# A change to a kernel

A Trainium2 kernel in Tile. Each change is traced through the code before it is run; then its result is given, and at the end why.

## The inputs

From the reference program:

~~~python
kernel_name = 'mk_xattn_ffn_d1_seqx_r4_3297f5'
~~~

The reference program's inputs, by name, type and shape:

~~~text
x: float32 [32, 256, 256]
ctx_1024: float32 [32, 77, 256]
L0_xattn_Wq: float32 [256, 256]
L0_xattn_bq: float32 [256]
L0_xattn_Wk: float32 [256, 256]
L0_xattn_bk: float32 [256]
L0_xattn_Wv: float32 [256, 256]
L0_xattn_bv: float32 [256]
L0_xattn_Wo: float32 [256, 256]
L0_xattn_bo: float32 [256]
L0_ffn_w1_w: float32 [1024, 256]
L0_ffn_w1_s: float32 [1024]
L0_ffn_w2_w: float32 [1024, 256]
L0_ffn_w2_s: float32 [1024]
L0_ffn_h1_w: float32 [1024, 1024]
L0_ffn_h1_s: float32 [1024]
L0_ffn_h2_w: float32 [1024, 1024]
L0_ffn_h2_s: float32 [1024]
L0_ffn_w3_w: float32 [256, 1024]
L0_ffn_w3_s: float32 [256]
~~~

## The kernel

This version passes the check below.

~~~python
import numpy as np
from contextlib import ExitStack
import concourse.bass as bass
import concourse.tile as tile
from concourse import mybir
from concourse.masks import make_identity
from concourse._compat import with_exitstack
F32 = mybir.dt.float32
F32R = mybir.dt.float32r
AF = mybir.ActivationFunctionType
ALU = mybir.AluOpType
AX = mybir.AxisListType
PSUM = bass.MemoryType.PSUM
DRAM = bass.MemoryType.DRAM
B, T, D, NKEY, H, HD, DH = 32, 256, 256, 77, 8, 32, 1024
P = 128
KT = B * NKEY
GB = 4
NG = GB * NKEY
HK = H * NKEY
HG = HK // 2
NC = 5
EPS = 1e-5
SCALE = 1.0 / float(np.sqrt(HD))
S1, S2, SH1, SH2, BQ, BK, BV = 0, 8, 16, 24, 32, 34, 36
PAIRS = [(0, 0), (1, 0), (2, 0), (2, 1), (3, 1), (4, 1)]
def value_pieces():
    out = []
    for h in range(H):
        at, end = h * NKEY, (h + 1) * NKEY
        while at < end:
            c = at // P
            n = min(end, (c + 1) * P) - at
            out.append((PAIRS.index((c, h // 4)), at - c * P, n, h, at - h * NKEY))
            at += n
    return out
def f32(ap):
    return ap.bitcast(F32)
@with_exitstack
def xattn_ffn(ctx: ExitStack, tc: tile.TileContext, x, yT, wqT, wkT, wvT, woT,
              w1T, w2T, h1T, h2T, w3T, vecs, rows, mask, out):
    nc = tc.nc
    const = ctx.enter_context(tc.tile_pool(name="const", bufs=1))
    dram = ctx.enter_context(tc.tile_pool(name="dram", bufs=1, space=DRAM))
    psf = ctx.enter_context(tc.tile_pool(name="psf", bufs=4, space=PSUM))
    psa = ctx.enter_context(tc.tile_pool(name="psa", bufs=2, space=PSUM))
    psb = ctx.enter_context(tc.tile_pool(name="psb", bufs=1, space=PSUM))
    ident = const.tile([P, P], F32, name="ident")
    make_identity(nc, ident)
    vec = const.tile([P, 38], F32, name="vec")
    nc.sync.dma_start(vec, vecs)
    row = const.tile([P, 2, D], F32, name="row")
    nc.sync.dma_start(row, rows.rearrange("p (a d) -> p a d", a=2))
    msk = const.tile([P, NKEY], F32, name="msk")
    nc.sync.dma_start(msk, mask)
    nhalf = const.tile([P, 2], F32, name="nhalf")
    nc.gpsimd.memset(nhalf, -0.5)
    kd = dram.tile([P, 4, KT], F32, name="kd")
    vd = dram.tile([NKEY, B, 2, D], F32, name="vd")
    def split_weight(pool, stage, src, name):
        st = stage.tile([P, 2, D], F32, name=f"st_{name}", tag="stw")
        nc.sync.dma_start(st, src.rearrange("(k p) n -> p k n", p=P))
        w = pool.tile([P, 2, 2, D], F32R, name=name)
        nc.scalar.copy(w[:, 0], st)
        nc.vector.tensor_sub(w[:, 1], st, f32(w[:, 0]))
        return w
    with tc.tile_pool(name="kvw", bufs=1) as kvw, tc.tile_pool(name="kv", bufs=2) as kv, tc.tile_pool(name="wst", bufs=2) as wst:
        wq = split_weight(const, wst, wqT, "wq")
        wo = split_weight(const, wst, woT, "wo")
        wk = split_weight(kvw, wst, wkT, "wk")
        wv = split_weight(kvw, wst, wvT, "wv")
        for q in range(B // GB):
            y = kv.tile([P, 2, NG], F32, tag="y", name=f"y{q}")
            nc.sync.dma_start(y, yT[:, q * NG:(q + 1) * NG].rearrange("(k p) n -> p k n", p=P))
            yr = kv.tile([P, 2, 2, NG], F32R, tag="yr", name=f"yr{q}")
            nc.scalar.copy(yr[:, 0], y)
            nc.vector.tensor_sub(yr[:, 1], y, f32(yr[:, 0]))
            kr = kv.tile([P, 2, 2, NG], F32R, tag="kr", name=f"kr{q}")
            for g in range(2):
                pk = psa.tile([P, 512], F32, tag="a", name=f"pk{q}_{g}")
                n = 0
                for k in range(2):
                    for (a, b) in ((0, 0), (0, 1), (1, 0)):
                        nc.tensor.matmul(pk[:, :NG], lhsT=wk[:, a, k, g * P:(g + 1) * P], rhs=yr[:, b, k],
                                         start=n == 0, stop=n == 5)
                        n += 1
                bk = vec[:, BK + g:BK + g + 1]
                nc.scalar.activation(kr[:, g, 0], pk[:, :NG], AF.Identity, bias=bk)
                nc.vector.scalar_tensor_tensor(kr[:, g, 1], pk[:, :NG], bk, f32(kr[:, g, 0]), ALU.add, ALU.subtract)
            nc.sync.dma_start(kd[:, :, q * NG:(q + 1) * NG], f32(kr.rearrange("p g s n -> p (g s) n")))
            vr = kv.tile([NKEY, GB, 2, D], F32R, tag="vr", name=f"vr{q}")
            for i in range(GB):
                pv = psf.tile([P, 512], F32, tag="f", name=f"pv{q}_{i}")
                n = 0
                for k in range(2):
                    for (a, b) in ((0, 0), (0, 1), (1, 0)):
                        nc.tensor.matmul(pv[:NKEY, :D], lhsT=yr[:, a, k, i * NKEY:(i + 1) * NKEY], rhs=wv[:, b, k],
                                         start=n == 0, stop=n == 5)
                        n += 1
                nc.scalar.copy(vr[:, i, 0], pv[:NKEY, :D])
                nc.vector.tensor_sub(vr[:, i, 1], pv[:NKEY, :D], f32(vr[:, i, 0]))
            nc.sync.dma_start(vd[:, q * GB:(q + 1) * GB], f32(vr))
    wf = {}
    for name, src, kk, n in (("w1", w1T, 2, DH), ("w2", w2T, 2, DH), ("h1", h1T, 8, DH), ("h2", h2T, 8, DH), ("w3", w3T, 8, D)):
        w = const.tile([P, kk, n], F32R, name=name)
        step = max(1, 1024 // n)
        for k in range(0, kk, step):
            nc.gpsimd.dma_start(w[:, k:k + step], src[k * P:(k + step) * P].rearrange("(k p) n -> p k n", p=P))
        wf[name] = w
    NB = 1
    kbs = [const.tile([P, 2, 2, 4, NKEY], F32R, name=f"kb{i}") for i in range(NB)]
    vbs = [const.tile([P, 6, 2, P], F32R, name=f"vb{i}") for i in range(NB)]
    pbs = [const.tile([P, NC * P], F32, name=f"pb{i}") for i in range(2)]
    for t in kbs + vbs:
        nc.gpsimd.memset(f32(t), 0.0)
    for t in pbs:
        nc.gpsimd.memset(t[:, HK:], 0.0)
    w1p = ctx.enter_context(tc.tile_pool(name="work1", bufs=1))
    w2p = ctx.enter_context(tc.tile_pool(name="work2", bufs=2))
    w3p = ctx.enter_context(tc.tile_pool(name="work3", bufs=3))
    def load(b):
        kb, vb = kbs[b % NB], vbs[b % NB]
        xt = w2p.tile([P, 2, D], F32, tag="x", name=f"x{b}")
        nc.sync.dma_start(xt, x[b * T:(b + 1) * T].rearrange("(t p) d -> p t d", p=P))
        for j in range(4):
            r = slice(j * HD, (j + 1) * HD)
            nc.sync.dma_start(f32(kb[r, :, :, j].rearrange("p g s n -> p (g s) n")), kd[r, :, b * NKEY:(b + 1) * NKEY])
        for (p, r0, n, h, k0) in value_pieces():
            nc.sync.dma_start(f32(vb[r0:r0 + n, p, :, (h % 4) * HD:(h % 4 + 1) * HD]), vd[k0:k0 + n, b, :, h * HD:(h + 1) * HD])
        return xt, kb, vb
    def layernorm_T(src, b, what):
        st = w2p.tile([P, 2, 6], F32, tag="st", name=f"st{what}{b}")
        mv = w2p.tile([P, 2, 2], F32, tag="mv", name=f"mv{what}{b}")
        for t in range(2):
            nc.vector.bn_stats(st[:, t], src[:, t])
        for t in range(2):
            nc.vector.bn_aggr(mv[:, t], st[:, t])
        ve = w2p.tile([P, 2], F32, tag="ve", name=f"ve{what}{b}")
        nc.vector.tensor_scalar_add(ve, mv[:, :, 1], EPS)
        rs = w2p.tile([P, 2], F32, tag="rs", name=f"rs{what}{b}")
        nc.gpsimd.tensor_tensor(rs, ve, nhalf, ALU.pow)
        xn = w1p.tile([P, 2, D], F32, tag="xn", name=f"xn{what}{b}")
        for t in range(2):
            nc.vector.tensor_scalar(xn[:, t], src[:, t], mv[:, t, 0:1], rs[:, t:t + 1], ALU.subtract, ALU.mult)
        yield
        ps = psa.tile([P, 2, T], F32, tag="a", name=f"pt{what}{b}")
        for k in range(2):
            for t in range(2):
                nc.tensor.transpose(ps[:, k, t * P:(t + 1) * P], xn[:, t, k * P:(k + 1) * P], ident)
        xr = w1p.tile([P, 2, 2, T], F32R, tag=f"xr{what}", name=f"xr{what}{b}")
        nc.scalar.copy(xr[:, 0], ps)
        nc.vector.tensor_sub(xr[:, 1], ps, f32(xr[:, 0]))
        yield
        return xr
    def attention(b, loaded, res):
        xt, kb, vb = loaded
        xr = yield from layernorm_T(xt, b, "a")
        nc.gpsimd.tensor_tensor(xt, xt, row[:, 0:1].to_broadcast([P, 2, D]), ALU.add)
        pq = psa.tile([P, 2, T], F32, tag="a", name=f"pq{b}")
        for g in range(2):
            n = 0
            for k in range(2):
                for (a, c) in ((0, 0), (0, 1), (1, 0)):
                    nc.tensor.matmul(pq[:, g], lhsT=wq[:, a, k, g * P:(g + 1) * P], rhs=xr[:, c, k], start=n == 0, stop=n == 5)
                    n += 1
        qr = w1p.tile([P, 2, 2, T], F32R, tag="qr", name=f"qr{b}")
        for g in range(2):
            bq = vec[:, BQ + g:BQ + g + 1]
            nc.scalar.activation(qr[:, 0, g], pq[:, g], AF.Identity, bias=bq)
            nc.vector.scalar_tensor_tensor(qr[:, 1, g], pq[:, g], bq, f32(qr[:, 0, g]), ALU.add, ALU.subtract)
        yield
        pr = w1p.tile([P, 2, NC, T], F32R, tag="pr", name=f"pr{b}")
        for t in range(2):
            tt = slice(t * P, (t + 1) * P)
            pl = psb.tile([P, 2, 512], F32, tag="b", name=f"pl{b}_{t}")
            for g in range(2):
                for n, (a, c) in enumerate(((0, 0), (0, 1), (1, 0))):
                    nc.tensor.matmul(pl[:, g, :HG], lhsT=qr[:, a, g, tt], rhs=kb[:, g, c].rearrange("p h n -> p (h n)"),
                                     start=n == 0, stop=n == 2)
            lv = pl[:, :, :HG].rearrange("p g (h n) -> p g h n", n=NKEY)
            s = w2p.tile([P, H, NKEY], F32, tag="s", name=f"s{b}_{t}")
            sv = s.rearrange("p (g h) n -> p g h n", g=2)
            mx = w2p.tile([P, H], F32, tag="mx", name=f"mx{b}_{t}")
            src = lv
            if t == 0:
                for g in range(2):
                    nc.vector.tensor_add(sv[:, g], lv[:, g], msk.unsqueeze(1).to_broadcast([P, 4, NKEY]))
                src = sv
            nc.vector.tensor_reduce(mx.rearrange("p (g h) -> p g h", g=2), src, AX.X, ALU.max)
            for g in range(2):
                nc.vector.tensor_sub(sv[:, g], src[:, g], mx[:, g * 4:(g + 1) * 4].unsqueeze(2).to_broadcast([P, 4, NKEY]))
            nc.scalar.activation(s, s, AF.Exp, scale=SCALE)
            sm = w2p.tile([P, H], F32, tag="sm", name=f"sm{b}_{t}")
            nc.vector.tensor_reduce(sm, s, AX.X, ALU.add)
            nc.vector.reciprocal(sm, sm)
            pb = pbs[t]
            nc.vector.tensor_mul(pb[:, :HK].rearrange("p (h n) -> p h n", n=NKEY), s, sm.unsqueeze(2).to_broadcast([P, H, NKEY]))
            yield
            pp = psb.tile([P, 8, P], F32, tag="b", name=f"pp{b}_{t}")
            for c in range(NC):
                nc.tensor.transpose(pp[:, c], pb[:, c * P:(c + 1) * P], ident)
            nc.scalar.copy(pr[:, 0, :, tt], pp[:, :NC])
            nc.vector.tensor_sub(pr[:, 1, :, tt], pp[:, :NC], f32(pr[:, 0, :, tt]))
            yield
        pc = psa.tile([P, 2, T], F32, tag="a", name=f"pc{b}")
        for g in range(2):
            n = 0
            for p, (c, gg) in enumerate(PAIRS):
                if gg != g:
                    continue
                for (a, e) in ((0, 0), (0, 1), (1, 0)):
                    nc.tensor.matmul(pc[:, g], lhsT=vb[:, p, a], rhs=pr[:, e, c], start=n == 0, stop=n == 8)
                    n += 1
        cr = w1p.tile([P, 2, 2, T], F32R, tag="cr", name=f"cr{b}")
        for g in range(2):
            bv = vec[:, BV + g:BV + g + 1]
            nc.scalar.activation(cr[:, 0, g], pc[:, g], AF.Identity, bias=bv)
            nc.vector.scalar_tensor_tensor(cr[:, 1, g], pc[:, g], bv, f32(cr[:, 0, g]), ALU.add, ALU.subtract)
        yield
        po = psa.tile([P, 2, D], F32, tag="a", name=f"po{b}")
        for t in range(2):
            n = 0
            for g in range(2):
                for (a, c) in ((0, 0), (0, 1), (1, 0)):
                    nc.tensor.matmul(po[:, t], lhsT=cr[:, a, g, t * P:(t + 1) * P], rhs=wo[:, c, g], start=n == 0, stop=n == 5)
                    n += 1
        x1 = w2p.tile([P, 2, D], F32, tag="x1", name=f"x1_{b}")
        nc.vector.tensor_add(x1, po, xt)
        x2r = yield from layernorm_T(x1, b, "f")
        res[b] = (x1, x2r)
    def split(h, tag, b, m):
        r = w1p.tile([P, 2, 2, T], F32R, tag=tag, name=f"{tag}_{b}", bufs=1)
        nc.scalar.copy(r[:, 0], h)
        nc.vector.tensor_sub(r[:, 1], h, f32(r[:, 0]))
        return r
    def group(ps, w, m, acts, nk, at=(0, None)):
        for k in range(nk):
            if not (at[0] <= k < (nk if at[1] is None else at[1])):
                continue
            for e in range(2):
                nc.tensor.matmul(ps, lhsT=w[:, k, m * P:(m + 1) * P], rhs=acts(e, k), start=k == 0 and e == 0, stop=k == nk - 1 and e == 1)
    def hidden(b, name, w, sv, acts):
        outs = []
        prev = None
        for mm in range(4):
            ps = psf.tile([P, 2, T], F32, tag="f", name=f"p{name}{b}_{mm}")
            for i in range(2):
                group(ps[:, i], w, 2 * mm + i, acts, 8)
            h = w3p.tile([P, 2, T], F32, tag="h", name=f"h{name}{b}_{mm}")
            for i in range(2):
                m = 2 * mm + i
                nc.scalar.activation(h[:, i], ps[:, i], AF.Gelu, scale=vec[:, sv + m:sv + m + 1])
            outs.append(split(h, f"r{name}{mm}", b, mm))
            yield
        return outs
    def ffn(b, res):
        x1, x2r = res.pop(b)
        a1 = []
        for mm in range(4):
            pg = psf.tile([P, 2, T], F32, tag="f", name=f"pg{b}_{mm}")
            pu = psf.tile([P, 2, T], F32, tag="f", name=f"pu{b}_{mm}")
            for i in range(2):
                group(pg[:, i], wf["w1"], 2 * mm + i, lambda e, k: x2r[:, e, k], 2)
            for i in range(2):
                group(pu[:, i], wf["w2"], 2 * mm + i, lambda e, k: x2r[:, e, k], 2)
            sg = w2p.tile([P, 2, T], F32, tag="sg", name=f"sg{b}_{mm}")
            h = w3p.tile([P, 2, T], F32, tag="h", name=f"h0{b}_{mm}")
            for i in range(2):
                m = 2 * mm + i
                nc.scalar.activation(sg[:, i], pg[:, i], AF.Silu, scale=vec[:, S1 + m:S1 + m + 1])
                nc.vector.scalar_tensor_tensor(h[:, i], pu[:, i], vec[:, S2 + m:S2 + m + 1], sg[:, i], ALU.mult, ALU.mult)
            a1.append(split(h, f"rA{mm}", b, mm))
            yield
        a2 = yield from hidden(b, "B", wf["h1"], SH1, lambda e, k: a1[k // 2][:, e, k % 2])
        a3 = yield from hidden(b, "A", wf["h2"], SH2, lambda e, k: a2[k // 2][:, e, k % 2])
        ps = psf.tile([P, 2, D], F32, tag="f", name=f"po3{b}")
        for t in range(2):
            for k in range(8):
                for e in range(2):
                    nc.tensor.matmul(ps[:, t], lhsT=a3[k // 2][:, e, k % 2, t * P:(t + 1) * P], rhs=wf["w3"][:, k],
                                     start=k == 0 and e == 0, stop=k == 7 and e == 1)
        o = w1p.tile([P, 2, D], F32, tag="o", name=f"o{b}")
        nc.vector.tensor_mul(o, ps, row[:, 1:2].to_broadcast([P, 2, D]))
        nc.gpsimd.tensor_tensor(o, o, x1, ALU.add)
        nc.sync.dma_start(out[b * T:(b + 1) * T].rearrange("(t p) d -> p t d", p=P), o)
        yield
    res = {}
    loaded = {0: load(0)}
    for _ in attention(0, loaded.pop(0), res):
        pass
    for b in range(B):
        att = None
        if b + 1 < B:
            loaded[b + 1] = load(b + 1)
            att = attention(b + 1, loaded.pop(b + 1), res)
        for _ in ffn(b, res):
            if att is not None:
                next(att, None)
        if att is not None:
            for _ in att:
                pass
_INS = ["x", "yT", "wqT", "wkT", "wvT", "woT", "w1T", "w2T", "h1T", "h2T", "w3T", "vecs", "rows", "mask"]
def kernel(x, ctx_1024, L0_xattn_Wq, L0_xattn_bq, L0_xattn_Wk, L0_xattn_bk, L0_xattn_Wv, L0_xattn_bv,
           L0_xattn_Wo, L0_xattn_bo, L0_ffn_w1_w, L0_ffn_w1_s, L0_ffn_w2_w, L0_ffn_w2_s, L0_ffn_h1_w,
           L0_ffn_h1_s, L0_ffn_h2_w, L0_ffn_h2_s, L0_ffn_w3_w, L0_ffn_w3_s):
    import concourse.bacc as bacc
    from concourse.bass_utils import run_bass_kernel_spmd
    c = np.ascontiguousarray
    tr = lambda w: c(np.asarray(w).T)
    col = lambda v: np.asarray(v).reshape(-1, P).T
    q, j = np.arange(P)[:, None], np.arange(NKEY)[None, :]
    arrays = {
        "x": c(np.asarray(x).reshape(B * T, D)),
        "yT": tr(np.asarray(ctx_1024).reshape(KT, D)),
        "wqT": tr(L0_xattn_Wq), "wkT": tr(L0_xattn_Wk), "wvT": tr(L0_xattn_Wv), "woT": tr(L0_xattn_Wo),
        "w1T": tr(L0_ffn_w1_w), "w2T": tr(L0_ffn_w2_w), "h1T": tr(L0_ffn_h1_w), "h2T": tr(L0_ffn_h2_w), "w3T": tr(L0_ffn_w3_w),
        "vecs": c(np.concatenate([col(v) for v in (L0_ffn_w1_s, L0_ffn_w2_s, L0_ffn_h1_s, L0_ffn_h2_s,
                                                   L0_xattn_bq, L0_xattn_bk, L0_xattn_bv)], axis=1)),
        "rows": c(np.broadcast_to(np.concatenate([np.asarray(L0_xattn_bo), np.asarray(L0_ffn_w3_s)])[None], (P, 2 * D))),
        "mask": np.where(j <= q, 0.0, -1e38).astype(np.float32),
    }
    nc = bacc.Bacc("TRN2", target_bir_lowering=False, num_devices=1)
    args = [nc.dram_tensor(f"in_{n}", arrays[n].shape, mybir.dt.from_np(arrays[n].dtype), kind="ExternalInput").ap() for n in _INS]
    args.append(nc.dram_tensor("out_0", (B * T, D), F32, kind="ExternalOutput").ap())
    with tile.TileContext(nc) as tc:
        xattn_ffn(tc, *args)
    r = run_bass_kernel_spmd(nc, [{f"in_{n}": arrays[n] for n in _INS}], core_ids=[0])
    return r.results[0]["out_0"].reshape(B, T, D)
~~~

## The check

Each version is built for the chip and then run in the instruction-level simulator with its race detector on. The run must end, and the outputs must be finite and agree with the reference within bounds. A version can fail by a data race, a semaphore race, a deadlock, NaN or inf, wrong values, a read of memory that it has not written, or a refusal by the build. The simulator fills memory that was never written with NaN and refuses most reads of bytes that still belong to an earlier tile. Tile gives a tile its slot at its first write; tiles of one tag take their slots in the order in which the code first writes them, while other ready work may be reordered; a deadlock over slots is found when the kernel is built. The race detector takes semaphore waits and drains, with what follows from them, as order. Queue order serves between TensorE's matmuls and transposes, except in the row-tile case below; on another engine it does not order a compute instruction's write after an earlier compute instruction's read, whatever the distance. It also counts as data races, when nothing orders them, two engines on one PSUM bank and 32-partition quadrant, reads included; two matmuls from different row tiles of one tiling mode into one bank and quadrant; and two Pool instructions in which different Q7 cores both read or both write the same 16 partitions, the cores being counted from each operand's start partition. A wait on an engine's compute instruction covers its earlier compute instructions. Most reads of SBUF or PSUM bytes last written under another tensor's name are refused, padding included.

## Change 1, to the kernel above

~~~diff
--- before.py
+++ after.py
@@ -4,7 +4,6 @@
 import concourse.tile as tile
 from concourse import mybir
 from concourse.masks import make_identity
-from concourse._compat import with_exitstack
 F32 = mybir.dt.float32
 F32R = mybir.dt.float32r
 AF = mybir.ActivationFunctionType
@@ -20,6 +19,7 @@
 HK = H * NKEY
 HG = HK // 2
 NC = 5
+NCHECK = 22
 EPS = 1e-5
 SCALE = 1.0 / float(np.sqrt(HD))
 S1, S2, SH1, SH2, BQ, BK, BV = 0, 8, 16, 24, 32, 34, 36
@@ -36,141 +36,119 @@
     return out
 def f32(ap):
     return ap.bitcast(F32)
-@with_exitstack
-def xattn_ffn(ctx: ExitStack, tc: tile.TileContext, x, yT, wqT, wkT, wvT, woT,
-              w1T, w2T, h1T, h2T, w3T, vecs, rows, mask, out):
+def xattn_ffn(tc: tile.TileContext, x, yT, wqT, wkT, wvT, woT, w1T, w2T, h1T, h2T, w3T, vecs, rows, mask, out):
     nc = tc.nc
-    const = ctx.enter_context(tc.tile_pool(name="const", bufs=1))
-    dram = ctx.enter_context(tc.tile_pool(name="dram", bufs=1, space=DRAM))
-    psf = ctx.enter_context(tc.tile_pool(name="psf", bufs=4, space=PSUM))
-    psa = ctx.enter_context(tc.tile_pool(name="psa", bufs=2, space=PSUM))
-    psb = ctx.enter_context(tc.tile_pool(name="psb", bufs=1, space=PSUM))
+    whole = ExitStack()
+    const = whole.enter_context(tc.tile_pool(name="const", bufs=1))
+    dram = whole.enter_context(tc.tile_pool(name="dram", bufs=1, space=DRAM))
     ident = const.tile([P, P], F32, name="ident")
     make_identity(nc, ident)
     vec = const.tile([P, 38], F32, name="vec")
     nc.sync.dma_start(vec, vecs)
     row = const.tile([P, 2, D], F32, name="row")
-    nc.sync.dma_start(row, rows.rearrange("p (a d) -> p a d", a=2))
-    msk = const.tile([P, NKEY], F32, name="msk")
-    nc.sync.dma_start(msk, mask)
     nhalf = const.tile([P, 2], F32, name="nhalf")
     nc.gpsimd.memset(nhalf, -0.5)
+    ones = const.tile([P, P], F32, name="ones")
+    nc.gpsimd.memset(ones, 1.0)
+    inexact = const.tile([P, NCHECK], F32, name="inexact")
+    nc.gpsimd.memset(inexact, 0.0)
     kd = dram.tile([P, 4, KT], F32, name="kd")
     vd = dram.tile([NKEY, B, 2, D], F32, name="vd")
-    def split_weight(pool, stage, src, name):
-        st = stage.tile([P, 2, D], F32, name=f"st_{name}", tag="stw")
-        nc.sync.dma_start(st, src.rearrange("(k p) n -> p k n", p=P))
-        w = pool.tile([P, 2, 2, D], F32R, name=name)
-        nc.scalar.copy(w[:, 0], st)
-        nc.vector.tensor_sub(w[:, 1], st, f32(w[:, 0]))
-        return w
-    with tc.tile_pool(name="kvw", bufs=1) as kvw, tc.tile_pool(name="kv", bufs=2) as kv, tc.tile_pool(name="wst", bufs=2) as wst:
-        wq = split_weight(const, wst, wqT, "wq")
-        wo = split_weight(const, wst, woT, "wo")
-        wk = split_weight(kvw, wst, wkT, "wk")
-        wv = split_weight(kvw, wst, wvT, "wv")
-        for q in range(B // GB):
-            y = kv.tile([P, 2, NG], F32, tag="y", name=f"y{q}")
-            nc.sync.dma_start(y, yT[:, q * NG:(q + 1) * NG].rearrange("(k p) n -> p k n", p=P))
-            yr = kv.tile([P, 2, 2, NG], F32R, tag="yr", name=f"yr{q}")
-            nc.scalar.copy(yr[:, 0], y)
-            nc.vector.tensor_sub(yr[:, 1], y, f32(yr[:, 0]))
-            kr = kv.tile([P, 2, 2, NG], F32R, tag="kr", name=f"kr{q}")
-            for g in range(2):
-                pk = psa.tile([P, 512], F32, tag="a", name=f"pk{q}_{g}")
-                n = 0
-                for k in range(2):
-                    for (a, b) in ((0, 0), (0, 1), (1, 0)):
-                        nc.tensor.matmul(pk[:, :NG], lhsT=wk[:, a, k, g * P:(g + 1) * P], rhs=yr[:, b, k],
-                                         start=n == 0, stop=n == 5)
-                        n += 1
-                bk = vec[:, BK + g:BK + g + 1]
-                nc.scalar.activation(kr[:, g, 0], pk[:, :NG], AF.Identity, bias=bk)
-                nc.vector.scalar_tensor_tensor(kr[:, g, 1], pk[:, :NG], bk, f32(kr[:, g, 0]), ALU.add, ALU.subtract)
-            nc.sync.dma_start(kd[:, :, q * NG:(q + 1) * NG], f32(kr.rearrange("p g s n -> p (g s) n")))
-            vr = kv.tile([NKEY, GB, 2, D], F32R, tag="vr", name=f"vr{q}")
-            for i in range(GB):
-                pv = psf.tile([P, 512], F32, tag="f", name=f"pv{q}_{i}")
-                n = 0
-                for k in range(2):
-                    for (a, b) in ((0, 0), (0, 1), (1, 0)):
-                        nc.tensor.matmul(pv[:NKEY, :D], lhsT=yr[:, a, k, i * NKEY:(i + 1) * NKEY], rhs=wv[:, b, k],
-                                         start=n == 0, stop=n == 5)
-                        n += 1
-                nc.scalar.copy(vr[:, i, 0], pv[:NKEY, :D])
-                nc.vector.tensor_sub(vr[:, i, 1], pv[:NKEY, :D], f32(vr[:, i, 0]))
-            nc.sync.dma_start(vd[:, q * GB:(q + 1) * GB], f32(vr))
-    wf = {}
-    for name, src, kk, n in (("w1", w1T, 2, DH), ("w2", w2T, 2, DH), ("h1", h1T, 8, DH), ("h2", h2T, 8, DH), ("w3", w3T, 8, D)):
-        w = const.tile([P, kk, n], F32R, name=name)
-        step = max(1, 1024 // n)
-        for k in range(0, kk, step):
-            nc.gpsimd.dma_start(w[:, k:k + step], src[k * P:(k + step) * P].rearrange("(k p) n -> p k n", p=P))
-        wf[name] = w
-    NB = 1
-    kbs = [const.tile([P, 2, 2, 4, NKEY], F32R, name=f"kb{i}") for i in range(NB)]
-    vbs = [const.tile([P, 6, 2, P], F32R, name=f"vb{i}") for i in range(NB)]
-    pbs = [const.tile([P, NC * P], F32, name=f"pb{i}") for i in range(2)]
-    for t in kbs + vbs:
-        nc.gpsimd.memset(f32(t), 0.0)
-    for t in pbs:
-        nc.gpsimd.memset(t[:, HK:], 0.0)
-    w1p = ctx.enter_context(tc.tile_pool(name="work1", bufs=1))
-    w2p = ctx.enter_context(tc.tile_pool(name="work2", bufs=2))
-    w3p = ctx.enter_context(tc.tile_pool(name="work3", bufs=3))
-    def load(b):
-        kb, vb = kbs[b % NB], vbs[b % NB]
-        xt = w2p.tile([P, 2, D], F32, tag="x", name=f"x{b}")
-        nc.sync.dma_start(xt, x[b * T:(b + 1) * T].rearrange("(t p) d -> p t d", p=P))
-        for j in range(4):
-            r = slice(j * HD, (j + 1) * HD)
-            nc.sync.dma_start(f32(kb[r, :, :, j].rearrange("p g s n -> p (g s) n")), kd[r, :, b * NKEY:(b + 1) * NKEY])
-        for (p, r0, n, h, k0) in value_pieces():
-            nc.sync.dma_start(f32(vb[r0:r0 + n, p, :, (h % 4) * HD:(h % 4 + 1) * HD]), vd[k0:k0 + n, b, :, h * HD:(h + 1) * HD])
-        return xt, kb, vb
-    def layernorm_T(src, b, what):
-        st = w2p.tile([P, 2, 6], F32, tag="st", name=f"st{what}{b}")
-        mv = w2p.tile([P, 2, 2], F32, tag="mv", name=f"mv{what}{b}")
+    x1d = dram.tile([B * T, D], F32, name="x1d")
+    sources = (("w1", w1T, 2, DH), ("w2", w2T, 2, DH), ("h1", h1T, 8, DH), ("h2", h2T, 8, DH), ("w3", w3T, 8, D))
+    def norm_rows(pool, src, name):
+        st = pool.tile([P, 2, 6], F32, tag="st", name=f"st{name}")
+        mv = pool.tile([P, 2, 2], F32, tag="mv", name=f"mv{name}")
         for t in range(2):
             nc.vector.bn_stats(st[:, t], src[:, t])
         for t in range(2):
             nc.vector.bn_aggr(mv[:, t], st[:, t])
-        ve = w2p.tile([P, 2], F32, tag="ve", name=f"ve{what}{b}")
+        ve = pool.tile([P, 2], F32, tag="ve", name=f"ve{name}")
         nc.vector.tensor_scalar_add(ve, mv[:, :, 1], EPS)
-        rs = w2p.tile([P, 2], F32, tag="rs", name=f"rs{what}{b}")
+        rs = pool.tile([P, 2], F32, tag="rs", name=f"rs{name}")
         nc.gpsimd.tensor_tensor(rs, ve, nhalf, ALU.pow)
-        xn = w1p.tile([P, 2, D], F32, tag="xn", name=f"xn{what}{b}")
+        xn = pool.tile([P, 2, D], F32, tag="xn", name=f"xn{name}")
         for t in range(2):
             nc.vector.tensor_scalar(xn[:, t], src[:, t], mv[:, t, 0:1], rs[:, t:t + 1], ALU.subtract, ALU.mult)
-        yield
-        ps = psa.tile([P, 2, T], F32, tag="a", name=f"pt{what}{b}")
-        for k in range(2):
-            for t in range(2):
-                nc.tensor.transpose(ps[:, k, t * P:(t + 1) * P], xn[:, t, k * P:(k + 1) * P], ident)
-        xr = w1p.tile([P, 2, 2, T], F32R, tag=f"xr{what}", name=f"xr{what}{b}")
-        nc.scalar.copy(xr[:, 0], ps)
-        nc.vector.tensor_sub(xr[:, 1], ps, f32(xr[:, 0]))
-        yield
-        return xr
-    def attention(b, loaded, res):
-        xt, kb, vb = loaded
-        xr = yield from layernorm_T(xt, b, "a")
-        nc.gpsimd.tensor_tensor(xt, xt, row[:, 0:1].to_broadcast([P, 2, D]), ALU.add)
-        pq = psa.tile([P, 2, T], F32, tag="a", name=f"pq{b}")
-        for g in range(2):
-            n = 0
+        return xn
+    def fast_path():
+        es = ExitStack()
+        fast = es.enter_context(tc.tile_pool(name="fast", bufs=1))
+        w1p = es.enter_context(tc.tile_pool(name="work1", bufs=1))
+        w2p = es.enter_context(tc.tile_pool(name="work2", bufs=2))
+        psf = es.enter_context(tc.tile_pool(name="psf", bufs=4, space=PSUM))
+        psa = es.enter_context(tc.tile_pool(name="psa", bufs=2, space=PSUM))
+        psb = es.enter_context(tc.tile_pool(name="psb", bufs=1, space=PSUM))
+        def load_x(b):
+            xt = w2p.tile([P, 2, D], F32, tag="x", name=f"x{b}")
+            nc.sync.dma_start(xt, x[b * T:(b + 1) * T].rearrange("(t p) d -> p t d", p=P))
+            return xt
+        S = {b: {} for b in range(B + 2)}
+        S[0]["x"] = load_x(0)
+        def split_weight(pool, stage, src, name):
+            st = stage.tile([P, 2, D], F32, name=f"st_{name}", tag="stw")
+            nc.sync.dma_start(st, src.rearrange("(k p) n -> p k n", p=P))
+            w = pool.tile([P, 2, 2, D], F32R, name=name)
+            nc.scalar.copy(w[:, 0], st)
+            nc.vector.tensor_sub(w[:, 1], st, f32(w[:, 0]))
+            return w
+        msk = fast.tile([P, NKEY], F32, name="msk")
+        kb = fast.tile([P, 2, 2, 4, NKEY], F32R, name="kb")
+        vb = fast.tile([P, 6, 2, P], F32R, name="vb")
+        pbs = [fast.tile([P, NC * P], F32, name=f"pb{i}") for i in range(2)]
+        for t in (kb, vb):
+            nc.gpsimd.memset(f32(t), 0.0)
+        for t in pbs:
+            nc.gpsimd.memset(t[:, HK:], 0.0)
+        wf = {}
+        for name, src, kk, n in sources:
+            wf[name] = fast.tile([P, kk, n], F32R, name=name)
+        def load_w(name):
+            _, src, kk, n = next(s for s in sources if s[0] == name)
+            step = max(1, 1024 // n)
+            for k in range(0, kk, step):
+                nc.gpsimd.dma_start(wf[name][:, k:k + step], src[k * P:(k + step) * P].rearrange("(k p) n -> p k n", p=P))
+        def load_kv(b):
+            for j in range(4):
+                r = slice(j * HD, (j + 1) * HD)
+                nc.sync.dma_start(f32(kb[r, :, :, j].rearrange("p g s n -> p (g s) n")), kd[r, :, b * NKEY:(b + 1) * NKEY])
+        def load_v(b):
+            for (p, r0, n, h, k0) in value_pieces():
+                nc.sync.dma_start(f32(vb[r0:r0 + n, p, :, (h % 4) * HD:(h % 4 + 1) * HD]), vd[k0:k0 + n, b, :, h * HD:(h + 1) * HD])
+        def transpose_split(xn, name):
+            ps = psa.tile([P, 2, T], F32, tag="a", name=f"pt{name}")
             for k in range(2):
-                for (a, c) in ((0, 0), (0, 1), (1, 0)):
-                    nc.tensor.matmul(pq[:, g], lhsT=wq[:, a, k, g * P:(g + 1) * P], rhs=xr[:, c, k], start=n == 0, stop=n == 5)
-                    n += 1
-        qr = w1p.tile([P, 2, 2, T], F32R, tag="qr", name=f"qr{b}")
-        for g in range(2):
-            bq = vec[:, BQ + g:BQ + g + 1]
-            nc.scalar.activation(qr[:, 0, g], pq[:, g], AF.Identity, bias=bq)
-            nc.vector.scalar_tensor_tensor(qr[:, 1, g], pq[:, g], bq, f32(qr[:, 0, g]), ALU.add, ALU.subtract)
-        yield
-        pr = w1p.tile([P, 2, NC, T], F32R, tag="pr", name=f"pr{b}")
-        for t in range(2):
+                for t in range(2):
+                    nc.tensor.transpose(ps[:, k, t * P:(t + 1) * P], xn[:, t, k * P:(k + 1) * P], ident)
+            xr = w1p.tile([P, 2, 2, T], F32R, tag=f"xr{name[0]}", name=f"xr{name}")
+            nc.scalar.copy(xr[:, 0], ps)
+            nc.vector.tensor_sub(xr[:, 1], ps, f32(xr[:, 0]))
+            return xr
+        def biased_split(ps, col, tag, b):
+            r = w1p.tile([P, 2, 2, T], F32R, tag=tag, name=f"{tag}{b}")
+            for g in range(2):
+                bias = vec[:, col + g:col + g + 1]
+                nc.scalar.activation(r[:, 0, g], ps[:, g], AF.Identity, bias=bias)
+                nc.vector.scalar_tensor_tensor(r[:, 1, g], ps[:, g], bias, f32(r[:, 0, g]), ALU.add, ALU.subtract)
+            return r
+        def a_norm(b):
+            xt = S[b]["x"]
+            S[b]["xn"] = norm_rows(w1p, xt, f"a{b}")
+            nc.gpsimd.tensor_tensor(xt, xt, row[:, 0:1].to_broadcast([P, 2, D]), ALU.add)
+        def a_transpose(b):
+            S[b]["xr"] = transpose_split(S[b].pop("xn"), f"a{b}")
+        def a_query(b):
+            xr = S[b].pop("xr")
+            pq = psa.tile([P, 2, T], F32, tag="a", name=f"pq{b}")
+            for g in range(2):
+                n = 0
+                for k in range(2):
+                    for (a, c) in ((0, 0), (0, 1), (1, 0)):
+                        nc.tensor.matmul(pq[:, g], lhsT=wq[:, a, k, g * P:(g + 1) * P], rhs=xr[:, c, k], start=n == 0, stop=n == 5)
+                        n += 1
+            S[b]["qr"] = biased_split(pq, BQ, "qr", b)
+        def a_logits(b, t):
+            qr = S[b]["qr"]
             tt = slice(t * P, (t + 1) * P)
             pl = psb.tile([P, 2, 512], F32, tag="b", name=f"pl{b}_{t}")
             for g in range(2):
@@ -189,116 +167,233 @@
             nc.vector.tensor_reduce(mx.rearrange("p (g h) -> p g h", g=2), src, AX.X, ALU.max)
             for g in range(2):
                 nc.vector.tensor_sub(sv[:, g], src[:, g], mx[:, g * 4:(g + 1) * 4].unsqueeze(2).to_broadcast([P, 4, NKEY]))
+            S[b][f"s{t}"] = s
+        def a_softmax(b, t):
+            s = S[b].pop(f"s{t}")
             nc.scalar.activation(s, s, AF.Exp, scale=SCALE)
             sm = w2p.tile([P, H], F32, tag="sm", name=f"sm{b}_{t}")
             nc.vector.tensor_reduce(sm, s, AX.X, ALU.add)
             nc.vector.reciprocal(sm, sm)
-            pb = pbs[t]
-            nc.vector.tensor_mul(pb[:, :HK].rearrange("p (h n) -> p h n", n=NKEY), s, sm.unsqueeze(2).to_broadcast([P, H, NKEY]))
-            yield
+            nc.vector.tensor_mul(pbs[t][:, :HK].rearrange("p (h n) -> p h n", n=NKEY), s, sm.unsqueeze(2).to_broadcast([P, H, NKEY]))
+        def a_probs(b, t):
+            if t == 0:
+                S[b]["pr"] = w1p.tile([P, 2, NC, T], F32R, tag="pr", name=f"pr{b}")
+            pr = S[b]["pr"]
+            tt = slice(t * P, (t + 1) * P)
             pp = psb.tile([P, 8, P], F32, tag="b", name=f"pp{b}_{t}")
             for c in range(NC):
-                nc.tensor.transpose(pp[:, c], pb[:, c * P:(c + 1) * P], ident)
+                nc.tensor.transpose(pp[:, c], pbs[t][:, c * P:(c + 1) * P], ident)
             nc.scalar.copy(pr[:, 0, :, tt], pp[:, :NC])
             nc.vector.tensor_sub(pr[:, 1, :, tt], pp[:, :NC], f32(pr[:, 0, :, tt]))
+        def a_values(b):
+            pr = S[b].pop("pr")
+            pc = psa.tile([P, 2, T], F32, tag="a", name=f"pc{b}")
+            for g in range(2):
+                n = 0
+                for p, (c, gg) in enumerate(PAIRS):
+                    if gg != g:
+                        continue
+                    for (a, e) in ((0, 0), (0, 1), (1, 0)):
+                        nc.tensor.matmul(pc[:, g], lhsT=vb[:, p, a], rhs=pr[:, e, c], start=n == 0, stop=n == 8)
+                        n += 1
+            S[b]["cr"] = biased_split(pc, BV, "cr", b)
+        def a_output(b):
+            cr, xt = S[b].pop("cr"), S[b].pop("x")
+            po = psa.tile([P, 2, D], F32, tag="a", name=f"po{b}")
+            for t in range(2):
+                n = 0
+                for g in range(2):
+                    for (a, c) in ((0, 0), (0, 1), (1, 0)):
+                        nc.tensor.matmul(po[:, t], lhsT=cr[:, a, g, t * P:(t + 1) * P], rhs=wo[:, c, g], start=n == 0, stop=n == 5)
+                        n += 1
+            x1 = w2p.tile([P, 2, D], F32, tag="x1", name=f"x1_{b}")
+            nc.vector.tensor_add(x1, po, xt)
+            nc.sync.dma_start(x1d[b * T:(b + 1) * T].rearrange("(t p) d -> p t d", p=P), x1)
+            S[b]["x1"] = x1
+            S[b]["xn"] = norm_rows(w1p, x1, f"f{b}")
+        def a_transpose2(b):
+            S[b]["x2r"] = transpose_split(S[b].pop("xn"), f"f{b}")
+        kvs = ExitStack()
+        kv = kvs.enter_context(tc.tile_pool(name="kv", bufs=2))
+        kvw = kvs.enter_context(tc.tile_pool(name="kvw", bufs=1))
+        wst = kvs.enter_context(tc.tile_pool(name="wst", bufs=2))
+        def load_y(q):
+            y = kv.tile([P, 2, NG], F32, tag="y", name=f"y{q}")
+            nc.sync.dma_start(y, yT[:, q * NG:(q + 1) * NG].rearrange("(k p) n -> p k n", p=P))
+            return y
+        wk = split_weight(kvw, wst, wkT, "wk")
+        ys = {0: load_y(0)}
+        wv = split_weight(kvw, wst, wvT, "wv")
+        wq = split_weight(fast, wst, wqT, "wq")
+        ys[1] = load_y(1)
+        nc.sync.dma_start(msk, mask)
+        nc.sync.dma_start(row, rows.rearrange("p (a d) -> p a d", a=2))
+        wo = split_weight(fast, wst, woT, "wo")
+        for name in ("w1", "w2", "h1", "h2", "w3"):
+            load_w(name)
+        def project(q):
+            y = ys.pop(q) if q in ys else load_y(q)
+            yr = kv.tile([P, 2, 2, NG], F32R, tag="yr", name=f"yr{q}")
+            nc.scalar.copy(yr[:, 0], y)
+            nc.vector.tensor_sub(yr[:, 1], y, f32(yr[:, 0]))
+            kr = kv.tile([P, 2, 2, NG], F32R, tag="kr", name=f"kr{q}")
+            for g in range(2):
+                pk = psf.tile([P, 512], F32, tag="f", name=f"pk{q}_{g}")
+                n = 0
+                for k in range(2):
+                    for (a, b) in ((0, 0), (0, 1), (1, 0)):
+                        nc.tensor.matmul(pk[:, :NG], lhsT=wk[:, a, k, g * P:(g + 1) * P], rhs=yr[:, b, k],
+                                         start=n == 0, stop=n == 5)
+                        n += 1
+                bk = vec[:, BK + g:BK + g + 1]
+                nc.scalar.activation(kr[:, g, 0], pk[:, :NG], AF.Identity, bias=bk)
+                nc.vector.scalar_tensor_tensor(kr[:, g, 1], pk[:, :NG], bk, f32(kr[:, g, 0]), ALU.add, ALU.subtract)
+            nc.sync.dma_start(kd[:, :, q * NG:(q + 1) * NG], f32(kr.rearrange("p g s n -> p (g s) n")))
             yield
-        pc = psa.tile([P, 2, T], F32, tag="a", name=f"pc{b}")
-        for g in range(2):
-            n = 0
-            for p, (c, gg) in enumerate(PAIRS):
-                if gg != g:
-                    continue
-                for (a, e) in ((0, 0), (0, 1), (1, 0)):
-                    nc.tensor.matmul(pc[:, g], lhsT=vb[:, p, a], rhs=pr[:, e, c], start=n == 0, stop=n == 8)
-                    n += 1
-        cr = w1p.tile([P, 2, 2, T], F32R, tag="cr", name=f"cr{b}")
-        for g in range(2):
-            bv = vec[:, BV + g:BV + g + 1]
-            nc.scalar.activation(cr[:, 0, g], pc[:, g], AF.Identity, bias=bv)
-            nc.vector.scalar_tensor_tensor(cr[:, 1, g], pc[:, g], bv, f32(cr[:, 0, g]), ALU.add, ALU.subtract)
+            for i in range(GB):
+                if i % 2 == 0:
+                    vr = kv.tile([NKEY, 2, 2, D], F32R, tag="vr", name=f"vr{q}_{i}")
+                pv = psf.tile([P, 512], F32, tag="f", name=f"pv{q}_{i}")
+                n = 0
+                for k in range(2):
+                    for (a, b) in ((0, 0), (0, 1), (1, 0)):
+                        nc.tensor.matmul(pv[:NKEY, :D], lhsT=yr[:, a, k, i * NKEY:(i + 1) * NKEY], rhs=wv[:, b, k],
+                                         start=n == 0, stop=n == 5)
+                        n += 1
+                nc.scalar.copy(vr[:, i % 2, 0], pv[:NKEY, :D])
+                nc.vector.tensor_sub(vr[:, i % 2, 1], pv[:NKEY, :D], f32(vr[:, i % 2, 0]))
+                if i % 2:
+                    at = q * GB + i - 1
+                    nc.sync.dma_start(vd[:, at:at + 2], f32(vr))
+                    yield
+        def keys_values():
+            for q in range(B // GB):
+                yield from project(q)
+        work = keys_values()
+        first = [(1, a_norm, 0), (1, a_transpose, 0), (1, a_query, 0), (1, load_kv, 0), (0, load_v, 0), (2, a_logits, 0, 0), (1, a_logits, 0, 1), (0, load_kv, 1),
+                 (0, a_softmax, 0, 0), (1, a_softmax, 0, 1), (2, a_probs, 0, 0), (2, a_probs, 0, 1),
+                 (2, a_values, 0), (0, load_v, 1), (2, a_output, 0), (2, a_transpose2, 0), (0, a_norm, 1), (1, a_transpose, 1), (1, a_query, 1),
+                 (1, a_logits, 1, 0)]
+        S[1]["x"] = load_x(1)
+        for n, f, *args in first:
+            for _ in range(n):
+                next(work, None)
+            f(*args)
+        for _ in work:
+            pass
+        kvs.close()
+        ffp = es.enter_context(tc.tile_pool(name="ff1", bufs=1))
+        ff2 = es.enter_context(tc.tile_pool(name="ff2", bufs=2))
+        ff3 = es.enter_context(tc.tile_pool(name="ff3", bufs=3))
+        def split(h, tag, b):
+            r = ffp.tile([P, 2, 2, T], F32R, tag=tag, name=f"{tag}_{b}")
+            nc.scalar.copy(r[:, 0], h)
+            nc.vector.tensor_sub(r[:, 1], h, f32(r[:, 0]))
+            return r
+        def group(ps, w, m, acts, ks, nk):
+            for k in ks:
+                for e in range(2):
+                    nc.tensor.matmul(ps, lhsT=w[:, k, m * P:(m + 1) * P], rhs=acts(e, k), start=k == 0 and e == 0, stop=k == nk - 1 and e == 1)
+        def hidden(b, name, w, sv, acts):
+            outs, ps = [], {}
+            def finish(mm):
+                h = ff3.tile([P, 2, T], F32, tag="h", name=f"h{name}{b}_{mm}")
+                for i in range(2):
+                    m = 2 * mm + i
+                    nc.scalar.activation(h[:, i], ps[mm][:, i], AF.Gelu, scale=vec[:, sv + m:sv + m + 1])
+                outs.append(split(h, f"r{name}{mm}", b))
+            for mm in range(2):
+                ps[mm] = psf.tile([P, 2, T], F32, tag="f", name=f"p{name}{b}_{mm}")
+                group(ps[mm][:, 0], w, 2 * mm, acts, range(6), 8)
+            for mm in range(2):
+                group(ps[mm][:, 0], w, 2 * mm, acts, range(6, 8), 8)
+            yield
+            for mm in range(4):
+                if mm not in ps:
+                    ps[mm] = psf.tile([P, 2, T], F32, tag="f", name=f"p{name}{b}_{mm}")
+                    group(ps[mm][:, 0], w, 2 * mm, acts, range(8), 8)
+                    yield
+                group(ps[mm][:, 1], w, 2 * mm + 1, acts, range(8), 8)
+                finish(mm)
+                yield
+            return outs
+        def ffn(b):
+            x1, x2r = S[b].pop("x1"), S[b].pop("x2r")
+            a1 = []
+            for mm in range(4):
+                pg = psf.tile([P, 2, T], F32, tag="f", name=f"pg{b}_{mm}")
+                pu = psf.tile([P, 2, T], F32, tag="f", name=f"pu{b}_{mm}")
+                for i in range(2):
+                    group(pg[:, i], wf["w1"], 2 * mm + i, lambda e, k: x2r[:, e, k], range(2), 2)
+                for i in range(2):
+                    group(pu[:, i], wf["w2"], 2 * mm + i, lambda e, k: x2r[:, e, k], range(2), 2)
+                sg = ff2.tile([P, 2, T], F32, tag="sg", name=f"sg{b}_{mm}")
+                h = ff3.tile([P, 2, T], F32, tag="h", name=f"h0{b}_{mm}")
+                for i in range(2):
+                    m = 2 * mm + i
+                    nc.scalar.activation(sg[:, i], pg[:, i], AF.Silu, scale=vec[:, S1 + m:S1 + m + 1])
+                    nc.vector.scalar_tensor_tensor(h[:, i], pu[:, i], vec[:, S2 + m:S2 + m + 1], sg[:, i], ALU.mult, ALU.mult)
+                a1.append(split(h, f"rA{mm}", b))
+                yield
+            a2 = yield from hidden(b, "B", wf["h1"], SH1, lambda e, k: a1[k // 2][:, e, k % 2])
+            a3 = yield from hidden(b, "A", wf["h2"], SH2, lambda e, k: a2[k // 2][:, e, k % 2])
+            ps = [psf.tile([P, D], F32, tag="f", name=f"po3{b}_{t}") for t in range(2)]
+            for ks in (range(6), range(6, 8)):
+                for t in range(2):
+                    for k in ks:
+                        for e in range(2):
+                            nc.tensor.matmul(ps[t], lhsT=a3[k // 2][:, e, k % 2, t * P:(t + 1) * P], rhs=wf["w3"][:, k],
+                                             start=k == 0 and e == 0, stop=k == 7 and e == 1)
+            o = ffp.tile([P, 2, D], F32, tag="o", name=f"o{b}")
+            for t in range(2):
+                nc.vector.tensor_mul(o[:, t], ps[t], row[:, 1])
+            nc.gpsimd.tensor_tensor(o, o, x1, ALU.add)
+            nc.sync.dma_start(out[b * T:(b + 1) * T].rearrange("(t p) d -> p t d", p=P), o)
+            yield
+        chunks = [(name, src, k, max(1, 1024 // n), n) for name, src, kk, n in sources for k in range(0, kk, max(1, 1024 // n))]
+        def check_weights(i):
+            name, src, k, step, n = chunks[i]
+            wt = ffp.tile([P, step, n], F32, tag="wt", name=f"wt{i}")
+            nc.sync.dma_start(wt, src[k * P:(k + step) * P].rearrange("(k p) n -> p k n", p=P))
+            ne = ffp.tile([P, step, n], mybir.dt.bfloat16, tag="ne", name=f"ne{i}")
+            nc.vector.scalar_tensor_tensor(ne, wt, 1.0, f32(wf[name][:, k:k + step]), ALU.mult, ALU.not_equal,
+                                           accum_out=inexact[:, i:i + 1])
+        hooks = {
+            0: [(a_logits, 1, 1), (load_kv, 2)],
+            1: [(a_norm, 2)],
+            3: [(a_transpose, 2)],
+            4: [(a_query, 2), (a_softmax, 1, 0), (a_softmax, 1, 1)],
+            7: [(a_probs, 1, 0)],
+            9: [(a_probs, 1, 1)],
+            11: [(a_values, 1), (load_v, 2)],
+            14: [(a_output, 1)],
+            17: [(a_transpose2, 1)],
+            18: [(a_logits, 2, 0)],
+        }
+        for b in range(B):
+            for i, _ in enumerate(run_steps(ffn(b), b, hooks, B)):
+                if i == 0 and b + 2 < B:
+                    S[b + 2]["x"] = load_x(b + 2)
+                if i == 5 and b < len(chunks):
+                    check_weights(b)
+        es.close()
+    def general_path():
+        pass
+    fast_path()
+    general_path()
+    whole.close()
+def run_steps(units, b, hooks, nb):
+    i = 0
+    while True:
+        for f, d, *args in hooks.get(i, ()):
+            if b + d < nb:
+                f(b + d, *args)
+        try:
+            next(units)
+        except StopIteration:
+            return
         yield
-        po = psa.tile([P, 2, D], F32, tag="a", name=f"po{b}")
-        for t in range(2):
-            n = 0
-            for g in range(2):
-                for (a, c) in ((0, 0), (0, 1), (1, 0)):
-                    nc.tensor.matmul(po[:, t], lhsT=cr[:, a, g, t * P:(t + 1) * P], rhs=wo[:, c, g], start=n == 0, stop=n == 5)
-                    n += 1
-        x1 = w2p.tile([P, 2, D], F32, tag="x1", name=f"x1_{b}")
-        nc.vector.tensor_add(x1, po, xt)
-        x2r = yield from layernorm_T(x1, b, "f")
-        res[b] = (x1, x2r)
-    def split(h, tag, b, m):
-        r = w1p.tile([P, 2, 2, T], F32R, tag=tag, name=f"{tag}_{b}", bufs=1)
-        nc.scalar.copy(r[:, 0], h)
-        nc.vector.tensor_sub(r[:, 1], h, f32(r[:, 0]))
-        return r
-    def group(ps, w, m, acts, nk, at=(0, None)):
-        for k in range(nk):
-            if not (at[0] <= k < (nk if at[1] is None else at[1])):
-                continue
-            for e in range(2):
-                nc.tensor.matmul(ps, lhsT=w[:, k, m * P:(m + 1) * P], rhs=acts(e, k), start=k == 0 and e == 0, stop=k == nk - 1 and e == 1)
-    def hidden(b, name, w, sv, acts):
-        outs = []
-        prev = None
-        for mm in range(4):
-            ps = psf.tile([P, 2, T], F32, tag="f", name=f"p{name}{b}_{mm}")
-            for i in range(2):
-                group(ps[:, i], w, 2 * mm + i, acts, 8)
-            h = w3p.tile([P, 2, T], F32, tag="h", name=f"h{name}{b}_{mm}")
-            for i in range(2):
-                m = 2 * mm + i
-                nc.scalar.activation(h[:, i], ps[:, i], AF.Gelu, scale=vec[:, sv + m:sv + m + 1])
-            outs.append(split(h, f"r{name}{mm}", b, mm))
-            yield
-        return outs
-    def ffn(b, res):
-        x1, x2r = res.pop(b)
-        a1 = []
-        for mm in range(4):
-            pg = psf.tile([P, 2, T], F32, tag="f", name=f"pg{b}_{mm}")
-            pu = psf.tile([P, 2, T], F32, tag="f", name=f"pu{b}_{mm}")
-            for i in range(2):
-                group(pg[:, i], wf["w1"], 2 * mm + i, lambda e, k: x2r[:, e, k], 2)
-            for i in range(2):
-                group(pu[:, i], wf["w2"], 2 * mm + i, lambda e, k: x2r[:, e, k], 2)
-            sg = w2p.tile([P, 2, T], F32, tag="sg", name=f"sg{b}_{mm}")
-            h = w3p.tile([P, 2, T], F32, tag="h", name=f"h0{b}_{mm}")
-            for i in range(2):
-                m = 2 * mm + i
-                nc.scalar.activation(sg[:, i], pg[:, i], AF.Silu, scale=vec[:, S1 + m:S1 + m + 1])
-                nc.vector.scalar_tensor_tensor(h[:, i], pu[:, i], vec[:, S2 + m:S2 + m + 1], sg[:, i], ALU.mult, ALU.mult)
-            a1.append(split(h, f"rA{mm}", b, mm))
-            yield
-        a2 = yield from hidden(b, "B", wf["h1"], SH1, lambda e, k: a1[k // 2][:, e, k % 2])
-        a3 = yield from hidden(b, "A", wf["h2"], SH2, lambda e, k: a2[k // 2][:, e, k % 2])
-        ps = psf.tile([P, 2, D], F32, tag="f", name=f"po3{b}")
-        for t in range(2):
-            for k in range(8):
-                for e in range(2):
-                    nc.tensor.matmul(ps[:, t], lhsT=a3[k // 2][:, e, k % 2, t * P:(t + 1) * P], rhs=wf["w3"][:, k],
-                                     start=k == 0 and e == 0, stop=k == 7 and e == 1)
-        o = w1p.tile([P, 2, D], F32, tag="o", name=f"o{b}")
-        nc.vector.tensor_mul(o, ps, row[:, 1:2].to_broadcast([P, 2, D]))
-        nc.gpsimd.tensor_tensor(o, o, x1, ALU.add)
-        nc.sync.dma_start(out[b * T:(b + 1) * T].rearrange("(t p) d -> p t d", p=P), o)
-        yield
-    res = {}
-    loaded = {0: load(0)}
-    for _ in attention(0, loaded.pop(0), res):
-        pass
-    for b in range(B):
-        att = None
-        if b + 1 < B:
-            loaded[b + 1] = load(b + 1)
-            att = attention(b + 1, loaded.pop(b + 1), res)
-        for _ in ffn(b, res):
-            if att is not None:
-                next(att, None)
-        if att is not None:
-            for _ in att:
-                pass
+        i += 1
 _INS = ["x", "yT", "wqT", "wkT", "wvT", "woT", "w1T", "w2T", "h1T", "h2T", "w3T", "vecs", "rows", "mask"]
 def kernel(x, ctx_1024, L0_xattn_Wq, L0_xattn_bq, L0_xattn_Wk, L0_xattn_bk, L0_xattn_Wv, L0_xattn_bv,
            L0_xattn_Wo, L0_xattn_bo, L0_ffn_w1_w, L0_ffn_w1_s, L0_ffn_w2_w, L0_ffn_w2_s, L0_ffn_h1_w,
~~~

### Trace

1. Hunks in order.
 - The decorator import goes and `NCHECK = 22` comes. `xattn_ffn` opens its pools through `ExitStack` objects by hand. New tiles in const and dram are `ones`, `inexact` and `x1d`.
 - `norm_rows` keeps its small tiles and `xn` in work1 (bufs 1). `fast_path` holds pools fast, work1, work2, psf, psa and psb; the attention generator becomes step functions over the dict `S`.
 - Softmax is cut into `a_logits`, `a_softmax` and `a_probs`.
 - Projection becomes the generator `project`, with `pk` in tag f and `vr` of two batches. It is interleaved by the list `first`.
 - Pools ff1, ff2 and ff3 open after `kvs.close()`. `hidden` issues in another order, and `po3` becomes two tiles.
 - `check_weights`, `hooks` and `run_steps` are added. `general_path` is empty.

2. SBUF bytes per partition, padded to 32.
 - const: 512+160+2048+32+512+96 = 3360.
 - fast: wq and wo 8192, msk 320, kb 4928, vb 6144, pb 5120, weights 8192+8192+32768+32768+8192 = 90112. Sum 114816.
 - work1: st 64, mv 32, ve 32, rs 32, xn 2048, xra 4096, xrf 4096, qr 4096, pr 10240, cr 4096. Sum 28832.
 - work2: 2·(2048+2464+32+32+2048) = 13248.
 - Base: 160256.
 - Projection phase: kv 2·(2464+4928+4928+4096) = 32832, kvw 8192, wst 4096. Total 205376.
 - FFN phase: ff1 8·4096+2048+4096+2048 = 40960, ff2 4096, ff3 6144. Total 211456.
 The Trainium skill's SBUF page gives 224 KiB less 16 KiB, about 208 KiB. The larger phase leaves about 1,400 bytes. It fits, narrowly; a small hidden reservation is a residual risk.

3. PSUM: psf has 4 one-bank slots, psa 2, and psb one slot of 4096 bytes, which is 2 banks. The total is 8 of 8. `po3` tiles of 1 KiB each sit in one-bank slots of tag f.

4. Is the pool nesting legal? `kvs` opens kv, kvw, wst after psb and closes before ff1 opens. `es.close()` and `whole.close()` follow in stack order. Each later tile over kv bytes is written fully before it is read: `sg[:, i]` and `h[:, i]` for both i, `r[:, 0]` and `r[:, 1]`, both halves of `o`, whole `wt`. No stale read.

5. Are `kd` and `vd` written before their reads? `project(0)` yields after the kd write, after vr for batches 0-1, and after 2-3.
 - The three `next(work)` before `a_norm`, `a_transpose` and `a_query` finish project(0). The fourth writes kd for q=1.
 - Then `load_kv(0)` and `load_v(0)` read batch 0; `load_kv(1)` and `load_v(1)` also read q=0 data.
 - The counts in `first` sum to 20 of 24 units, and `for _ in work: pass` runs the other 4 before any `load_kv(2)`. The last trip, q=7, writes vd batches 28-31. Order closes.

6. Who writes `row`, `msk`, `vec` first? Their DMAs precede the `first` loop in code. `a_norm` reads `row` and `a_logits` reads `msk` only from that loop on, so tracked dependencies exist. `S[1]["x"] = load_x(1)` also precedes `a_norm(1)`.

7. How many units has `ffn`? The first layer yields 4. Each `hidden` yields 1, then 1+1 for mm 0 and 1, then 2+2 for mm 2 and 3: 7. The sum is 4+7+7+1 = 19, indices 0-18. Hook 18 is therefore reached before the last `next(units)`; at i=19 there is no hook, and `StopIteration` is caught.

8. Steady trip b=10. Hook 0 runs `a_logits(11,1)`, while `a_logits(11,0)` ran at hook 18 of b=9. Then `load_kv(12)` overwrites kb after both reads of 11. After unit 0, `load_x(12)` takes the slot of x10, last read in `a_output(10)` at hook 14 of b=9. Hook 1 runs `a_norm(12)`, which finds `S[12]["x"]`.
 - qr: `a_query(12)` at hook 4 follows the last read of qr11 at hook 0.
 - s: s11_0 and s11_1 use both slots, freed at hook 4; s12_0 comes at hook 18.
 - xn: written at 1 and read at 3; written at 14 and read at 17.
 - xrf: x2r11 at hook 17 follows the reads of x2r10 in units 0-3.
 - x1: x1_11 at hook 14 takes the slot of x1_9; x1_10 stays in the other until `tensor_tensor(o, o, x1, ALU.add)`.
 - vb: `a_values(11)` precedes `load_v(12)`. No slot cycle arises.

9. Ends. At b=0 the prologue has supplied x2r0, xn and qr for 1, and `a_logits(1, 0)`. At b=30, d=1 reaches batch 31 and d=2 is skipped. At b=31 every hook fails `b + d < nb`. `a_logits(31,0)` was issued at b=29 with its kb from hook 0 of b=29. Every popped key exists.

10. psb order: pl_0 (hook 18), pl_1 (hook 0), pp_0 (7), pp_1 (9). The mask adds (t=0) or the reduce and subtractions (t=1) end pl before the next tile, so one slot suffices. In `a_softmax` both `pbs[t]` are rewritten after the previous `a_probs` transposes. Columns 616-639 hold the memset zeros.

11. Does interleaving accumulations break the written bits? In `hidden`, `ps[0][:, 0]` and `ps[1][:, 0]` lie in different banks and stay open over k=0..5, then finish with 6 and 7. `group(ps[mm][:, 1], ...)` starts only after half 0 has ended. The PSUM page says a start clears bits over the bank and keeps data, so half 0 survives. The two `po3` groups are likewise in separate banks. At most two open tiles of tag f exist, with four slots.

12. Does reusing tag rA hurt? Hidden A writes `rA0` in `finish(0)`, after all hidden B matmuls reading a1. Matmuls of hidden A read rB. The next batch writes rA0 after the po3 matmuls. In-order code gives no cycle.

13. Engines on one bank: `biased_split` lets ScalarE and VectorE read the two halves of one bank. The accesses are tracked by bank, so they are serialised. Each PSUM-reading VectorE instruction has one PSUM input; `tensor_mul(o[:, t], ps[t], row[:, 1])` has one too. No Pool instruction touches PSUM.

14. `check_weights`: chunks count 2+2+8+8+2 = 22, matching `NCHECK` and `b < len(chunks)`. `wt` is 1024 elements for both step 1 and step 4. Inputs are two SBUF tensors starting at partition 0. `ne` is bf16 while the accumulator goes to an fp32 column.
 Could the bf16 output trip a low-precision check? The accumulated result itself is fp32, and `ne` is only 0 or 1. The builder's rule is not printed, so this stays a small risk. `inexact` was memset first and is never read, so no output depends on it.

15. `x1d` is a DRAM tile with 8192 rows, written in slices of 256 and never read. Its leading size exceeds 128, but it is DRAM, not SBUF; the Trainium skill does not give a limit. `ones` is also unused.

16. Numerics: the split products, mask, scales and residual match the former version. With `general_path` doing nothing, the weights still pass through F32R as they did before. `accum_out` touches nothing used later.

17. No ordering, slot or value fault was found. The riskiest access is the 211456-byte FFN phase over recycled kv space, closed by `kvs.close()` and the sum in step 2. The riskiest reordered read is `a_logits(b+2, 0)`, closed by `load_kv(b+2)` at hook 0. Remaining doubt lies with the builder, over space or the accumulator output. The forecast is a pass.

Verdict before the run: it passes the check (chance of passing: 82 in 100).

### Result

The version passed the check.

## Why change 1 passed

A near version deadlocked:

~~~text
DeadlockException: Deadlock detected!
Tile xna1_704 (needed by I-705, InstTensorScalarPtr from kernel.py::72) is waiting for a slot of tag 'xn' of pool 'work1' (bufs=1); all of that tag's slots are held by xnf0_691.
Tile x3_1616 (needed by I-1617, InstDMACopy from kernel.py::84) is waiting for a slot of tag 'x' of pool 'work2' (bufs=2); all of that tag's slots are held by x1_168, x2_981.
Tile mva2_984 (needed by I-987, InstBNStatsAggregate from kernel.py::65) is waiting for a slot of tag 'mv' of pool 'work1' (bufs=1); all of that tag's slots are held by mva1_695.
If the tiles on a line above must be live at the same time, raise bufs= for their tag or give some of them another tag.
[cut]
~~~

From that version to this one:

~~~diff
--- before.py
+++ after.py
@@ -273,6 +273,6 @@
         first = [(1, a_norm, 0), (1, a_transpose, 0), (1, a_query, 0), (1, load_kv, 0), (0, load_v, 0), (2, a_logits, 0, 0), (1, a_logits, 0, 1), (0, load_kv, 1),
                  (0, a_softmax, 0, 0), (1, a_softmax, 0, 1), (2, a_probs, 0, 0), (2, a_probs, 0, 1),
-                 (2, a_values, 0), (0, load_v, 1), (2, a_output, 0), (0, a_norm, 1), (1, a_transpose, 1), (1, a_query, 1),
-                 (1, a_transpose2, 0), (1, a_logits, 1, 0)]
+                 (2, a_values, 0), (0, load_v, 1), (2, a_output, 0), (2, a_transpose2, 0), (0, a_norm, 1), (1, a_transpose, 1), (1, a_query, 1),
+                 (1, a_logits, 1, 0)]
         S[1]["x"] = load_x(1)
         for n, f, *args in first:
~~~

The tightest place is the single slot of tag `xn` in `work1`. Both `a_norm` and `a_output` fill it through `norm_rows`, and only a transpose step releases it.

In this version `(2, a_transpose2, 0)` stands directly after `(2, a_output, 0)` and before `(0, a_norm, 1)`. So the four transposes that read `xnf0` come before the first write of `xna1`.

The near version placed `(1, a_transpose2, 0)` after `a_norm`, `a_transpose` and `a_query` of batch 1. Its message shows `xna1_704` waiting while `xnf0_691` holds the slot.

The readers of `xnf0` could not run ahead either, a link the message does not print and that is likely from the code. They write `ptf0` in tag `a` of `psa`, whose first write follows those of `pta1` and `pq1`. `pta1` needs `xna1`, which closes the cycle. The `x3_1616` and `mva2_984` lines are likely knock-on waits.

The deciding rule is the check's statement that tiles of one tag are first written in code order, applied to the single slot of tag `xn` and, likely, to tag `a` as well; the message confirms the held slot. In the main loop the pairs are also separate: hooks 1 and 3, then 14 and 17.

On a chip. No chip run of this version is shown, and a pass in the simulator leaves that open.

The trace in hindsight. The forecast was right, but the prologue's `xn` order, the place where the near version broke, was not walked. Step 8 tested `xn` only at b=10 ("written at 1 and read at 3; written at 14 and read at 17"), which holds, and step 17 ranked other risks first.

Step 5 is false: "The counts in `first` sum to 20 of 24 units" and "run the other 4". The counts sum to 21, leaving 3; its ordering conclusion stands.

Step 9 is false: "supplied x2r0, xn and qr for 1". `a_transpose(1)` has already popped that `xn`; `qr` and `s0` remain.

The pass settles the doubts in steps 2, 14 and 15 for the build: the space, the bf16 output with `accum_out`, and the large DRAM tile. Step 14 rested on an unprinted builder rule.

To carry over. When a generator is recut into hand-ordered steps, walk the prologue as well as the steady loop for each tag with `bufs=1`, and check that the last reader of one tile stands before the next first write. Follow that reader's own output tag too, since its first-write order can close the cycle.
